# Two-layer transformer with attention, mixture-of-experts routing and a ternary-weight feed-forward

A Trainium2 kernel in raw Bass, and a series of changes to it. Each change is traced through the code, then its result is given.

The kernel builds a token table from the codebook, gathers rows into `resid`, runs two attention layers with a routed expert layer between them, and ends with a feed-forward block on ternary weights. Each engine runs its own instruction stream, and `skewed` unrolls the steps by two, so that `b` picks one of two buffer slots while several rows are in flight. In the last block vector normalises and quantizes a row, tensor multiplies it, scalar computes tanh and copies out of PSUM, and gpsimd forms the product `fp` and its quantized form `fpq`. Semaphores order the engines against each other: `seen(eng, s, i, k, per)` waits for `i * per + k`, and the local `then` helpers make vector wait for its own instruction. `CH` and `PR` are the numbers of chained vector instructions per row, shared with the waits on gpsimd.

## The inputs

The reference program's inputs, by name, type and shape:

~~~text
x: int32 [32, 128]
L0_tok_codebook: float32 [2048, 256]
L0_tok_W1: float32 [256, 1024]
L0_tok_b1: float32 [1024]
L0_tok_W2: float32 [1024, 256]
L0_tok_b2: float32 [256]
L0_attn_g_ln: float32 [256]
L0_attn_Wq: float32 [256, 256]
L0_attn_Wkv: float32 [256, 512]
L0_attn_Wo: float32 [256, 256]
L0_ffn_gate_w: float32 [8, 256]
L0_ffn_gate_bias: float32 [8]
L0_ffn_w1: float32 [8, 256, 256]
L0_ffn_w3: float32 [8, 256, 256]
L0_ffn_w2: float32 [8, 256, 256]
L0_ffn_sw1: float32 [512, 256]
L0_ffn_sw3: float32 [512, 256]
L0_ffn_sw2: float32 [256, 512]
L1_attn_w_attn: float32 [256, 768]
L1_attn_b_attn: float32 [768]
L1_attn_la_attn: float32 [256, 16]
L1_attn_lb_attn: float32 [16, 768]
L1_attn_w_proj: float32 [256, 256]
L1_attn_b_proj: float32 [256]
L1_attn_la_proj: float32 [256, 16]
L1_attn_lb_proj: float32 [16, 256]
L1_attn_kv_scale: float32 []
L1_attn_kv_zero_point: float32 []
L1_ffn_w_gate: float32 [1024, 256]
L1_ffn_w_up: float32 [1024, 256]
L1_ffn_w_down: float32 [256, 1024]
~~~

## The kernel

This version passes the check below. Parts that the changes do not touch are left out, as marked.

~~~python
from contextlib import ExitStack
import concourse.bass as bass
from concourse import mybir
F32 = mybir.dt.float32
BF16 = mybir.dt.bfloat16
U32 = mybir.dt.uint32
I32 = mybir.dt.int32
ALU = mybir.AluOpType
ACT = mybir.ActivationFunctionType
AX = mybir.AxisListType
P = 128
D = 256
KD = D // P
H = 16
DH = D // H
HPB = P // DH
SLOT = 32
EPS = 1e-5
ROUND = 1.5 * 2.0 ** 23
MASKED = -1e30
BIG = 1e30
def build(nc, x_t, codebook_t, tok_w1, tok_b1, tok_w2, tok_b2,
# ... lines 23 to 25 left out
    SEQ = x_t.shape[1]
    ROWS = codebook_t.shape[1]
    HID = tok_w1.shape[1]
    E = gate_wt.shape[1]
    EA = w13.shape[0]
    INTER = w2.shape[1]
    INNER = w_down.shape[0]
    RANK = la_attn_t.shape[0]
    KH, KI, KN = HID // P, INTER // P, INNER // P
    GS = 4
    GT = GS * P
    G = SEQ // GS
    TG = ROWS // 512
    NS = EA - E
    TOP = 2
    NT = TOP * SEQ + E
    FILLS = 8
    table = nc.dram_tensor("token_table", (ROWS, D), F32).ap()
    placed_x = nc.dram_tensor("placed_x", (NT * P, D), F32).ap()
    placed_y = nc.dram_tensor("placed_y", (NT * P, D), F32).ap()
    with ExitStack() as ctx:
        def sb(name, shape, dt=F32, at=None):
            return (at or ctx).enter_context(nc.sbuf_tensor(name, shape, dt))
        def sem(name):
            return ctx.enter_context(nc.semaphore(name))
        PS = ctx.enter_context(nc.psum_tensor("banks", [P, 8, 512], F32))
# ... lines 52 to 87 left out
        wscale = sb("wscale", [P, 4])
        winv = sb("winv", [P, 4])
        with ExitStack() as t_:
            cb = sb("cb", [P, KD, ROWS], at=t_)
# ... lines 92 to 102 left out
        with ExitStack() as a_:
# ... lines 104 to 112 left out
            V = sb("V", [P, 2, H, SLOT], at=a_)
# ... lines 114 to 120 left out
        with ExitStack() as m_:
# ... lines 122 to 128 left out
            with ExitStack() as s_:
# ... lines 130 to 133 left out
                PAD = SEQ // 2
# ... lines 135 to 138 left out
                selected = sb("selected", [P, SEQ, E], at=r_)
                per_token = sb("per_token", [P, SEQ], at=r_)
                counts = [sb(f"counts{i}", [P, PAD + SEQ, E], at=r_) for i in range(3)]
                tiles = [sb(f"tiles{i}", [P, E + E], at=r_) for i in range(3)]
                start = sb("start", [P, E], at=r_)
                place_f = sb("place_f", [P, SEQ, TOP], at=r_)
                tile_no = sb("tile_no", [P, NT], at=r_)
                beyond = scratch[:].rearrange("p a s e -> p (a s e)")[:, 0:NT * (E - 1)].rearrange("p (n e) -> p n e", e=E - 1)
                tile_expert_f = sb("tile_expert_f", [P, NT], at=r_)
            with ExitStack() as e_:
                ex = sb("ex", [P, 2, D], at=e_)
                exT = sb("exT", [P, 2, KD, P], at=e_)
                etanh = sb("etanh", [P, 2, INTER], at=e_)
                eact = sb("eact", [P, 2, INTER], at=e_)
                eh = sb("eh", [P, 2, INTER], at=e_)
                ehT = sb("ehT", [P, KI, P], at=e_)
                ey = sb("ey", [P, 2, D], at=e_)
        with ExitStack() as f_:
            fstats = sb("fstats", [P, 6], at=f_)
            fmv = sb("fmv", [P, 2, 2], at=f_)
            fvar = sb("fvar", [P, 2], at=f_)
            frstd = sb("frstd", [P, 2], at=f_)
            fxn = sb("fxn", [P, D], at=f_)
            fq = sb("fq", [P, 2, D], at=f_)
            fxT = sb("fxT", [P, KD, P], BF16, at=f_)
            fs = sb("fs", [P, 2, 6], at=f_)
            fm = sb("fm", [P, 2, 3], at=f_)
            ft = sb("ft", [P, INNER], at=f_)
            fh = sb("fh", [P, 2, INNER], at=f_)
            fu = sb("fu", [P, 2, INNER], at=f_)
            fp = sb("fp", [P, 2, INNER], at=f_)
            fpq = sb("fpq", [P, 2, INNER], at=f_)
            fpT = sb("fpT", [P, KN, P], BF16, at=f_)
        tok_first = sem("tok_first_loaded")
        tok_in, idx_in, attn_in, exp_in, ffn_in = (sem(f"{n}_loaded") for n in ("tok", "idx", "attn", "experts", "ffn"))
        consts = sem("consts_ready")
        prep = sem("prep_step")
        lora_psum = sem("lora_psum")
        lora_added = sem("lora_added")
        wsum_psum = sem("wsum_psum")
        weights_ready = sem("weights_ready")
        wst_summed = sem("wst_summed")
        wst_quantized = sem("wst_quantized")
        t_hid_psum, t_hid, t_row_psum, t_row = (sem(n) for n in ("t_hid_psum", "t_hid", "t_row_psum", "t_row"))
        t_store = [sem(f"table_stored{b}") for b in range(4)]
        gathered = [sem(f"gathered{b}") for b in range(2)]
        names = ("stats aggr var rstd xn xT_psum xT qk_psum q k_read k keys v_psum v_read v_ones v chain s_psum rmax shifted prob pT_psum pT"
                 " o_psum oraw o2_psum rden onrm oT_psum oT y_psum resid biased").split()
        A = [{n: sem(f"a{i}_{n}") for n in names if i or n not in ("k_read", "chain", "biased")} for i in range(2)]
        M = {n: sem(f"m_{n}") for n in ("stats aggr var rstd xn xT_psum xT route_psum route_exp route_max kept chain selected"
                                        " prefix_psum routed").split()}
        S = {n: sem(f"s_{n}") for n in "staged xT_psum xT up_psum tanh half hT down_psum resid".split()}
        T = {n: sem(f"t_{n}") for n in "xT_psum xT up_psum tanh half h hT_psum hT down_psum y".split()}
# ... lines 192 to 197 left out
        F = {n: sem(f"f_{n}") for n in ("stats aggr var rstd chain pchain fscale q q_psum xT up_psum tanh u half kept prod scales pq pq_psum pT"
                                        " down_psum resid").split()}
        stored = sem("out_stored")
        def seen(eng, s, i, k=1, per=1, n=SEQ):
            if isinstance(i, int) and not 0 <= i < n:
                return
            eng.wait_ge(s, i * per + k)
        def has(i, n=SEQ):
            return not isinstance(i, int) or 0 <= i < n
        def row(t, i):
            return t[:, i] if isinstance(i, int) else t[:, bass.ds(i, 1)].rearrange("p a d -> p (a d)")
        def pair(i):
            return i // 2
        def spread(v, n):
            return v.unsqueeze(2).broadcast_to([P, v.shape[1], n])
        def skewed(eng, step, n, before, behind):
            first = behind
            last = (n - before - first) // 2 * 2 + first
            for s in range(-before, first):
                step(s, s % 2)
            with eng.Fori(0, (last - first) // 2, 1) as j:
                for b in range(2):
                    step(j * 2 + (first + b), (first + b) % 2)
            for s in range(last, n + behind):
                step(s, s % 2)
        block = ctx.enter_context(nc.Block())
        def kt(a):
            return a.rearrange("(k p) n -> p k n", p=P)
        @block.sync
        def _(sp):
            cb_in = kt(codebook_t)
            sp.dma_start(tw1[:], kt(tok_w1)).then_inc(tok_first, 16)
            sp.dma_start(cb[:, :, 0:512], cb_in[:, :, 0:512]).then_inc(tok_first, 16)
            sp.dma_start(tb1[:], tok_b1).then_inc(tok_first, 16)
            sp.dma_start(tw2[:], kt(tok_w2)).then_inc(tok_in, 16)
            sp.dma_start(tb2[:], tok_b2).then_inc(tok_in, 16)
            sp.dma_start(cb[:, :, 512:], cb_in[:, :, 512:]).then_inc(tok_in, 16)
            sp.dma_start(idx[:], x_t).then_inc(idx_in, 16)
            for dst, src in ((ident, ident_in), (causal, causal_in), (own[0], own_in), (gln, g_ln), (bqk, b_qk), (bv, b_v),
                             (bproj, b_proj), (kvs, kv_scale), (kvz, kv_zero), (gbias, gate_bias), (rank, rank_in),
                             (earlier, earlier_in),
                             (la1, la_attn_t), (lb1, lb_attn), (la2, la_proj_t), (lb2, lb_proj)):
                sp.dma_start(dst[:], src).then_inc(attn_in, 16)
            for dst, src in ((wqkv[0], w_qkv0), (wout[0], w_out0), (wqkv[1], w_qkv1), (wout[1], w_proj), (gw, gate_wt)):
                sp.dma_start(dst[:], kt(src)).then_inc(attn_in, 16)
            for n in range(4 * TG):
                sp.wait_ge(t_row, n + 1)
                sp.dma_start(table[n * P:(n + 1) * P, :], trow[:, n % 4, :]).then_inc(t_store[n % 4], 16)
            sp.wait_ge(A[0]["resid"], SEQ)
            sp.dma_start(tile_no[:], tile_no_in).then_inc(tile_in[0], 16)
            sp.wait_ge(scattered, 16 * TOP * SEQ)
            sp.wait_ge(S["resid"], G * NS * GS)
            def tile_rows(dram, j):
                if isinstance(j, int):
                    return dram[j * P:(j + 1) * P, :]
                return dram[bass.ds(j * P, P), :]
            def tile_step(j, b):
                if has(j + 5, NT):
                    seen(sp, T["xT_psum"], j + 3, 1, 1, NT)
                    sp.dma_start(ex[:, 1 - b, :], tile_rows(placed_x, j + 5)).then_inc(tile_in[1 - b], 16)
                if has(j, NT):
                    seen(sp, T["y"], j, 1, 1, NT)
                    sp.dma_start(tile_rows(placed_y, j), ey[:, b, :]).then_inc(tile_out[b], 16)
            skewed(sp, tile_step, NT, 5, 2)
            with sp.Fori(0, SEQ, 1) as i:
                sp.wait_ge(F["resid"], i + 1)
                sp.dma_start(out[bass.ds(i, 1)].rearrange("a p d -> p (a d)"), row(resid, i)).then_inc(stored, 16)
            sp.wait_ge(stored, 16 * SEQ)
        ATTN_LOADS = 21 * 16
        CH, PR = 6, 5
        @block.gpsimd
        def _(pool):
            pool.memset(minus_half[:], -0.5).then_inc(consts, 1)
            pool.memset(ones[:], 1.0).then_inc(consts, 1)
            pool.memset(minus_round[:], -ROUND).then_inc(consts, 1)
            pool.memset(zeros[:], 0.0).then_inc(consts, 1)
            for n in range(2 * (KD + 1)):
                if 0 < n <= KD + 1:
                    pool.wait_ge(wst_summed, n)
                if n > KD + 1:
                    pool.wait_ge(wst_quantized, n - KD - 1)
                k = n % (KD + 1)
                if k < KD:
                    pool.dma_start(wst[:], w_gu[k * P:(k + 1) * P, :]).then_inc(ffn_in, 16)
                else:
                    pool.dma_start(wst[:].rearrange("p (k n) -> p k n", k=KN), kt(w_down)).then_inc(ffn_in, 16)
            pool.wait_ge(idx_in, 16)
            pool.wait_ge(consts, 1)
            for t in range(4):
                pool.wait_ge(t_store[t], 16 * TG)
            def gather(i):
                pool.indirect_dma_start(resid[:, i, :], None, table,
                                        bass.IndirectOffsetOnAxis(ap=idx[:, i:i + 1].bitcast(U32), axis=0)).then_inc(gathered[i % 2], 16)
            def attention(layer):
                a = A[layer]
                def step(s, b):
# ... lines 294 to 316 left out
                    if layer == 1 and has(s + 5):
                        for c in range(TOP):
                            pool.indirect_dma_start(yrow[:, 1 - b, c, :], None, placed_y,
                                                    bass.IndirectOffsetOnAxis(ap=place_now[:, 1 - b, c:c + 1].bitcast(U32), axis=0))\
                                .then_inc(y_gathered[1 - b], 16)
# ... lines 322 to 326 left out
            attention(0)
            for g in range(G):
                pool.wait_ge(M["var"], g + 1)
                if g:
                    pool.wait_ge(M["xn"], GS * g)
                pool.tensor_tensor(mrstd[:], mvar[:], minus_half[:], ALU.pow).then_inc(M["rstd"], 1)
            pool.wait_ge(M["routed"], 1)
            pool.wait_ge(M["kept"], G)
            pool.wait_ge(places_filled, 16 * FILLS)
            for s in range(SEQ):
                for c in range(TOP):
                    pool.indirect_dma_start(placed_x, bass.IndirectOffsetOnAxis(ap=place[:, s, c:c + 1].bitcast(U32), axis=0),
                                            mxn[:, s, :], None).then_inc(scattered, 16)
            for b in range(2):
                pool.wait_ge(tile_out[b], 16 * NT // 2)
            attention(1)
            def ffn_step(s, b):
                if has(s):
                    seen(pool, F["half"], s)
                    seen(pool, F["u"], s)
                    seen(pool, F["pq"], s - 2)
                    pool.tensor_tensor(fp[:, b, :], fh[:, b, :], fu[:, b, :], ALU.mult).then_inc(F["prod"], 1)
                if has(s - 1):
                    seen(pool, F["pchain"], s - 1, PR, PR)
                    seen(pool, F["pq_psum"], s - 3)
                if has(s + 3):
                    seen(pool, F["var"], s + 3)
                    seen(pool, F["chain"], s + 1, 1, CH)
                    pool.tensor_tensor(frstd[:, 1 - b:2 - b], fvar[:, 1 - b:2 - b], minus_half[:, 0:1], ALU.pow).then_inc(F["rstd"], 1)
                if has(s - 1):
                    pool.tensor_scalar(fpq[:, 1 - b, :], fp[:, 1 - b, :], fm[:, 1 - b, 2:3], ROUND, ALU.mult, ALU.add).then_inc(F["pq"], 1)
            skewed(pool, ffn_step, SEQ, 3, 3)
        @block.tensor
        def _(pe):
            def prepare():
                pe.wait_ge(attn_in, ATTN_LOADS)
                for n, (la, lb, k, lo, hi) in enumerate(((la1, lb1, 0, 0, 512), (la1, lb1, 0, 512, 768),
                                                         (la1, lb1, 1, 0, 512), (la1, lb1, 1, 512, 768),
                                                         (la2, lb2, 0, 0, 256), (la2, lb2, 1, 0, 256))):
                    if n >= 3:
                        pe.wait_ge(lora_added, n - 2)
                    pe.matmul(PS[:, 4 + n % 3, 0:hi - lo], la[:, k * P:(k + 1) * P], lb[:, lo:hi], start=True, stop=True).then_inc(lora_psum, 1)
            def weight_sums():
                pe.wait_ge(consts, 3)
                pe.wait_ge(wst_summed, 3)
                pe.matmul(PS[:, 7, 0:4], ones[:], wabs[:], start=True, stop=True).then_inc(wsum_psum, 1)
            pe.wait_ge(tok_first, 48)
            for t in range(TG):
                if t == 1:
                    prepare()
                for m in range(KH):
                    n = t * KH + m
                    if n >= 2:
                        pe.wait_ge(t_hid, n - 1)
                    if t == 1 and m == 6:
                        weight_sums()
# ... lines 383 to 517 left out
            def route_step(g, b):
                xn_turn(g + 1, 1 - b, M)
                route(g, b)
            skewed(pe, route_step, G, 1, 0)
            def prefixes():
                pe.wait_ge(M["selected"], 1)
                sel = selected[:].rearrange("p s e -> p (s e)")
                pe.matmul(PS[:, 4, 0:SEQ * E], earlier[:], sel, start=True, stop=True)
                pe.matmul(PS[:, 4, SEQ * E:2 * SEQ * E], ones[:], sel, start=True, stop=True).then_inc(M["prefix_psum"], 1)
# ... lines 527 to 602 left out
            def tile_step(j, b):
                tile_turn(j + 3, 1 - b)
                hidden_turn(j, b)
                tile_up(j + 2, b)
                tile_down(j, b)
# ... lines 608 to 628 left out
            def p_turn(s, b):
                if has(s):
                    seen(pe, F["pq"], s)
                    seen(pe, F["pT"], s - 1)
                    for k in range(KN):
                        mm = pe.transpose(PS[:, 5 + k // 4, k % 4 * P:(k % 4 + 1) * P], fpq[:, b, k * P:(k + 1) * P], ident[:])
                    mm.then_inc(F["pq_psum"], 1)
            def ffn_down(s):
# ... lines 637 to 642 left out
            def ffn_step(s, b):
                ffn_up(s + 1)
                ffn_down(s - 2)
                q_turn(s + 2, b)
                p_turn(s - 1, 1 - b)
            skewed(pe, ffn_step, SEQ, 2, 2)
        @block.scalar
        def _(act):
            act.wait_ge(tok_first, 48)
            def expert_loads():
                for e in range(EA):
                    act.dma_start(w13_sb[:, e], kt(w13[e])).then_inc(exp_in, 16)
                    act.dma_start(w2_sb[:, e], kt(w2[e])).then_inc(exp_in, 16)
# ... lines 656 to 672 left out
            def attention(layer):
                a = A[layer]
                def x_copy(s):
                    if has(s):
                        seen(act, a["xT_psum"], s)
                        nc.scalar.copy(xT[:].rearrange("p k n -> p (k n)"), PS[:, 6, 0:D]).then_inc(a["xT"], 1)
                def o_copy(s):
                    if has(s):
                        seen(act, a["oT_psum"], s)
                        seen(act, a["y_psum"], s - 1)
                        nc.scalar.copy(oT[:].rearrange("p k n -> p (k n)"), PS[:, 7, 0:D]).then_inc(a["oT"], 1)
# ... lines 684 to 689 left out
                def q_copy(s, b):
                    if has(s):
# ... lines 692 to 696 left out
                        else:
                            for k in range(KD):
                                ins = nc.scalar.activation(qT[:, b, k, :], PS[:, 6, k * P:(k + 1) * P], ACT.Identity,
                                                           bias=bq_scaled[:, k:k + 1], scale=DH ** -0.5)
                            ins.then_inc(a["q"], 1)
                def exps(s, b):
                    if has(s):
                        seen(act, a["shifted"], s)
                        v = prob[:, b].rearrange("p a n -> p (a n)")
                        nc.scalar.activation(v, v, ACT.Exp).then_inc(a["prob"], 1)
                def raw_copy(s):
                    if has(s):
                        seen(act, a["o_psum"], s)
                        seen(act, a["o2_psum"], s - 1)
                        nc.scalar.copy(oraw[:].rearrange("p a n -> p (a n)"), PS[:, 4, :]).then_inc(a["oraw"], 1)
# ... lines 712 to 732 left out
            def route_step(g, b):
                xT_copy(g, b, M)
                if has(g, G):
                    seen(act, M["xn"], g, GS, GS, G)
                    dst = mxn[:, g * GS:(g + 1) * GS] if isinstance(g, int) else mxn[:, bass.ds(g * GS, GS)]
                    nc.scalar.copy(dst.rearrange("p t d -> p (t d)"), staged[:, b].rearrange("p t d -> p (t d)")).then_inc(M["kept"], 1)
            skewed(act, route_step, G, 0, 2)
            def shared_step(g, b):
                if has(g, G):
                    for e in range(NS):
                        for h in range(KI):
# ... lines 744 to 747 left out
                            else:
                                seen(act, S["half"], g - 1, NS * KI - 1 + n, NS * KI, G)
                            nc.scalar.activation(tnh[:, h, :], PS[:, 2 * h], ACT.Tanh, scale=0.5).then_inc(S["tanh"], 1)
                        if e == 0:
                            xT_copy(g + 1, 1 - b, S)
# ... lines 753 to 760 left out
            def tile_copy(j, b):
                if has(j, NT):
                    seen(act, T["xT_psum"], j, 1, 1, NT)
                    seen(act, T["up_psum"], j - 2, 1, 1, NT)
                    nc.scalar.copy(exT[:, b].rearrange("p k n -> p (k n)"), PS[:, 2, 0:D]).then_inc(T["xT"], 1)
            def hidden_copy(j):
                if has(j, NT):
                    seen(act, T["hT_psum"], j, 1, 1, NT)
                    seen(act, T["down_psum"], j - 1, 1, 1, NT)
                    nc.scalar.copy(ehT[:].rearrange("p k n -> p (k n)"), PS[:, 3, 0:INTER]).then_inc(T["hT"], 1)
            def tile_tanh(j, b):
                if has(j, NT):
                    seen(act, T["up_psum"], j, 1, 1, NT)
                    seen(act, T["half"], j - 2, 1, 1, NT)
                    nc.scalar.activation(etanh[:, b, :], PS[:, b, 0:INTER], ACT.Tanh, scale=0.5).then_inc(T["tanh"], 1)
            def tile_step(j, b):
                tile_copy(j + 3, 1 - b)
                hidden_copy(j)
                tile_tanh(j + 2, b)
            act.wait_ge(S["resid"], G * NS * GS)
            skewed(act, tile_step, NT, 3, 2)
            act.wait_ge(T["y"], NT)
            attention(1)
            act.wait_ge(A[1]["resid"], SEQ)
            def fx_copy(s):
                if has(s):
                    seen(act, F["q_psum"], s)
                    seen(act, F["up_psum"], s - 1)
                    nc.scalar.activation(fxT[:].rearrange("p k n -> p (k n)"), PS[:, 4, 0:D], ACT.Identity, bias=minus_round[:, 0:1])\
                      .then_inc(F["xT"], 1)
            def ftanh(s, b):
                if has(s):
                    seen(act, F["up_psum"], s)
                    seen(act, F["scales"], s)
                    seen(act, F["half"], s - 1)
                    nc.scalar.activation(ft[:], PS[:, 0:2].rearrange("p a n -> p (a n)"), ACT.Tanh, scale=fs[:, b, 4:5]).then_inc(F["tanh"], 1)
            def fu_copy(s, b):
                if has(s):
                    seen(act, F["prod"], s - 2)
                    nc.scalar.copy(fu[:, b, :], PS[:, 2:4].rearrange("p a n -> p (a n)")).then_inc(F["u"], 1)
            def fp_copy(s):
                if has(s):
                    seen(act, F["pq_psum"], s)
                    seen(act, F["down_psum"], s - 1)
                    nc.scalar.activation(fpT[:].rearrange("p k n -> p (k n)"), PS[:, 5:7].rearrange("p a n -> p (a n)"), ACT.Identity,
                                         bias=minus_round[:, 0:1]).then_inc(F["pT"], 1)
            def ffn_step(s, b):
                ftanh(s + 1, 1 - b)
                fx_copy(s + 2)
                fu_copy(s + 1, 1 - b)
                fp_copy(s - 1)
            skewed(act, ffn_step, SEQ, 2, 2)
        @block.vector
        def _(dve):
            done = [0]
            def after_me(ins):
                done[0] += 1
                ins.then_inc(prep, 1)
                dve.wait_ge(prep, done[0])
            dve.wait_ge(attn_in, ATTN_LOADS)
            dve.tensor_copy(ident_b[:], ident[:])
            for c in range(4):
                dve.tensor_copy(causal_b[:, c, :], causal[:])
            dve.tensor_scalar(bq_scaled[:], bqk[:, 0:KD], DH ** -0.5, None, ALU.mult)
            after_me(dve.reciprocal(kvinv[:], kvs[:]))
            v = wst[:].rearrange("p (u n) -> p u n", u=2)
            dve.wait_ge(ffn_in, 16)
            dve.tensor_reduce(wabs[:, 0:2], v, AX.X, ALU.add, apply_absolute_value=True).then_inc(wst_summed, 1)
            def table_rows(t):
                dve.wait_ge(tok_in, 48)
                for n in range(4 * t, 4 * t + 4):
                    dve.wait_ge(t_row_psum, n + 1)
                    if n >= 4:
                        dve.wait_ge(t_store[n % 4], 16 * (n // 4))
                    dve.tensor_tensor(trow[:, n % 4, :], PS[:, 2 + n % 2, 0:D], tb2[:], ALU.add).then_inc(t_row, 1)
            table_rows(0)
            dve.tensor_scalar(own[1][:], own[0][:], kvs[:, 0:1], None, ALU.mult)
            for k in range(KD):
                dve.tensor_scalar(wqkv[0][:, k, :], wqkv[0][:, k, :], gln[:, k:k + 1], None, ALU.mult)
            for n, (w, k, lo, hi) in enumerate(((wqkv[1], 0, 0, 512), (wqkv[1], 0, 512, 768), (wqkv[1], 1, 0, 512),
                                                (wqkv[1], 1, 512, 768), (wout[1], 0, 0, 256), (wout[1], 1, 0, 256))):
                dve.wait_ge(lora_psum, n + 1)
                dve.scalar_tensor_tensor(w[:, k, lo:hi], PS[:, 4 + n % 3, 0:hi - lo], 2.0, w[:, k, lo:hi], ALU.mult, ALU.add)\
                   .then_inc(lora_added, 1)
            dve.wait_ge(ffn_in, 32)
            dve.tensor_reduce(wabs[:, 2:4], v, AX.X, ALU.add, apply_absolute_value=True).then_inc(wst_summed, 1)
            dve.wait_ge(wst_summed, 2)
            after_me(dve.tensor_tensor(wabs[:, 0:2], wabs[:, 0:2], wabs[:, 2:4], ALU.add))
            after_me(dve.memset(wabs[:, 3:4], 0.0))
            dve.wait_ge(ffn_in, 48)
            dve.tensor_reduce(wabs[:, 2:3], wst[:], AX.X, ALU.add, apply_absolute_value=True).then_inc(wst_summed, 1)
            dve.wait_ge(wsum_psum, 1)
            after_me(dve.tensor_scalar(wmean[:], PS[:, 7, 0:4], 1.0 / (D * INNER), EPS, ALU.mult, ALU.max))
            after_me(dve.reciprocal(wscale[:], wmean[:]))
            after_me(dve.reciprocal(winv[:], wscale[:]))
            def ternary(dst, src, which):
                after_me(dve.tensor_scalar(src, src, wscale[:, which:which + 1], ROUND, ALU.mult, ALU.add))
                after_me(dve.tensor_scalar(src, src, -ROUND, 1.0, ALU.add, ALU.min))
                return dve.tensor_scalar(dst, src, -1.0, None, ALU.max)
            for n in range(KD):
                if n:
                    table_rows(1)
                dve.wait_ge(ffn_in, 64 + 16 * n)
                after_me(ternary(wgu_q[:, n, 0:INNER], wst[:, 0:INNER], 0))
                ternary(wgu_q[:, n, INNER:], wst[:, INNER:], 1).then_inc(wst_quantized, 1)
            table_rows(2)
            dve.wait_ge(ffn_in, 96)
            ternary(wdn_q[:].rearrange("p k n -> p (k n)"), wst[:], 2).then_inc(weights_ready, 1)
            for t in range(3, TG):
                table_rows(t)
            def attention(layer):
                a = A[layer]
                if layer == 0:
                    for t in range(4):
                        dve.wait_ge(t_store[t], 16 * TG)
                dve.memset(V[:].rearrange("p b h n -> p (b h n)"), 1.0).then_inc(a["v_ones"], 1)
                dve.wait_ge(a["v_ones"], 1)
                def norm(s, b):
                    if has(s):
                        seen(dve, a["rstd"], s)
                        seen(dve, a["xT_psum"], s - 1)
                        dve.tensor_scalar(xn[:], row(resid, s), mv[:, b, 0:1], rstd[:, b:b + 1], ALU.subtract, ALU.mult).then_inc(a["xn"], 1)
# ... lines 883 to 902 left out
                def values(s, b):
                    if has(s) and layer == 0:
                        seen(dve, a["v_psum"], s)
                        dve.tensor_copy(kv[:, b, D:2 * D], PS[:, 7, 0:D]).then_inc(a["v_read"], 1)
                def fake_quant(s, b):
                    if has(s) and layer == 1:
# ... lines 909 to 912 left out
                        for k in range(KD):
                            ins = dve.tensor_scalar(kv[:, b, k * P:(k + 1) * P], PS[:, 6, D + k * P:D + (k + 1) * P],
                                                    bqk[:, KD + k:KD + k + 1], None, ALU.add)
                        ins.then_inc(a["k_read"], 1)
                        seen(dve, a["v_psum"], s)
# ... lines 918 to 923 left out
                        seen(dve, a["chain"], s, 2, 4)
                        dve.tensor_scalar(t, t, ROUND, -ROUND, ALU.add, ALU.add).then_inc(a["chain"], 1)
                        seen(dve, a["chain"], s, 3, 4)
                        dve.tensor_scalar(kv[:, b, 0:D], kv[:, b, 0:D], kvz[:, 0:1], None, ALU.subtract).then_inc(a["k"], 1)
                        dve.tensor_scalar(kv[:, b, D:2 * D], kv[:, b, D:2 * D], kvz[:, 0:1], kvs[:, 0:1],
                                          ALU.subtract, ALU.mult).then_inc(a["chain"], 1)
# ... lines 930 to 957 left out
                def moments_end(s, b):
                    if has(s):
# ... lines 960 to 963 left out
                        else:
                            dve.tensor_scalar(varp[:, b:b + 1], mv[:, b, 1:2], EPS, None, ALU.add).then_inc(a["var"], 1)
                def step(s, b):
                    if layer == 1:
# ... lines 968 to 982 left out
            def moments(g):
                if has(g, G):
                    for t in range(GS):
                        ins = dve.bn_stats(mstats[:, t, :], row(resid, g * GS + t))
                    ins.then_inc(M["stats"], 1)
            def moments_end(g, b):
                if has(g, G):
# ... lines 990 to 992 left out
                    seen(dve, M["aggr"], g, 1, 1, G)
                    dve.tensor_scalar(mvar[:], mmv[:, b, :, 1], EPS, None, ALU.add).then_inc(M["var"], 1)
            def norm(g, b):
                seen(dve, M["stats"], g + 1, 1, 1, G)
                if has(g, G):
                    seen(dve, M["rstd"], g, 1, 1, G)
                    seen(dve, M["xn"], g - 1, GS, GS, G)
                    seen(dve, M["xT_psum"], g - 2, KD, KD, G)
                    seen(dve, M["kept"], g - 2, 1, 1, G)
                    for t in range(GS):
                        dve.tensor_scalar(staged[:, b, t, :], row(resid, g * GS + t), mmv[:, b, t, 0:1], mrstd[:, t:t + 1],
                                          ALU.subtract, ALU.mult).then_inc(M["xn"], 1)
            def route_step(g, b):
                moments(g + 1)
                norm(g, b)
                moments_end(g + 1, 1 - b)
            skewed(dve, route_step, G, 1, 2)
            n_chain = [0]
            def then(ins):
                n_chain[0] += 1
                ins.then_inc(M["chain"], 1)
                dve.wait_ge(M["chain"], n_chain[0])
            def over(v, n=E):
                return spread(v, n)
            def each(v, n):
                return v.unsqueeze(1).broadcast_to([P, n, v.shape[1]])
            def total(dst, src):
                then(dve.tensor_reduce(dst, src, AX.X, ALU.add))
# ... lines 1021 to 1044 left out
            def count():
# ... lines 1046 to 1048 left out
                g_all = gate[:].rearrange("p c s -> p (c s)")
                then(dve.tensor_scalar(g_all, g_all, 0.5, None, ALU.mult))
                dve.wait_ge(M["prefix_psum"], 1)
                then(dve.tensor_copy(selected[:].rearrange("p s e -> p (s e)"), PS[:, 4, 0:SEQ * E]))
# ... lines 1053 to 1059 left out
            def set_places(upto):
                then(dve.tensor_scalar(tiles[0][:, E:], upto[:, PAD + SEQ - 1, :], 1.0 / P, (P / 2 - 0.5) / P, ALU.mult, ALU.add))
                then(dve.tensor_scalar(tiles[0][:, E:], tiles[0][:, E:], ROUND, -ROUND, ALU.add, ALU.add))
                t_at, d, flip = 0, 1, 1
                while d < E:
# ... lines 1065 to 1067 left out
                then(dve.tensor_tensor(start[:], ends[:, E:], tiles[0][:, E:], ALU.subtract))
                then(dve.tensor_scalar(start[:], start[:], float(P), None, ALU.mult))
                then(dve.tensor_tensor(biased, upto[:, PAD:, :], selected[:], ALU.add))
                then(dve.tensor_tensor(biased, biased, counts[0][:, PAD:, :], ALU.subtract))
# ... lines 1072 to 1080 left out
            def shared_add(g, e):
                if not has(g, G):
                    return
                for t in range(GS):
# ... lines 1085 to 1087 left out
                    dve.scalar_tensor_tensor(r, PS[:, 4 + t // 2, t % 2 * D:(t % 2 + 1) * D], 0.5, r,
                                             ALU.mult, ALU.add).then_inc(S["resid"], 1)
            dve.wait_ge(M["kept"], G)
            def stage(g, b):
                if has(g, G):
# ... lines 1093 to 1096 left out
            def shared_step(g, b):
# ... lines 1098 to 1100 left out
                if has(g, G):
                    for e in range(NS):
                        if first and e:
                            upto = count()
                        for h in range(KI):
                            n = e * KI + h
                            seen(dve, S["tanh"], g, n + 1, NS * KI, G)
                            dve.scalar_tensor_tensor(act_[:, h, :], tnh[:, h, :], 1.0, PS[:, 2 * h], ALU.add, ALU.mult).then_inc(S["half"], 1)
                            seen(dve, S["half"], g, n + 1, NS * KI, G)
# ... lines 1110 to 1122 left out
            def tile_hidden(j, b):
                if has(j, NT):
                    seen(dve, T["tanh"], j, 1, 1, NT)
                    dve.scalar_tensor_tensor(eact[:, b, :], etanh[:, b, :], 1.0, PS[:, b, 0:INTER], ALU.add, ALU.mult).then_inc(T["half"], 1)
                    seen(dve, T["half"], j, 1, 1, NT)
# ... lines 1128 to 1135 left out
            def tile_step(j, b):
                tile_hidden(j + 2, b)
                tile_result(j, b)
            skewed(dve, tile_step, NT, 3, 2)
            for b in range(2):
                dve.wait_ge(tile_out[b], 16 * NT // 2)
            attention(1)
            def ffn_moments(s, b):
                if has(s):
                    dve.bn_stats(fstats[:], row(resid, s)).then_inc(F["stats"], 1)
            def ffn_moments_end(s, b):
                if has(s):
                    dve.bn_aggr(fmv[:, b, :], fstats[:]).then_inc(F["aggr"], 1)
                    seen(dve, F["aggr"], s)
                    dve.tensor_scalar(fvar[:, b:b + 1], fmv[:, b, 1:2], EPS, None, ALU.add).then_inc(F["var"], 1)
            def ffn_quant(s, b):
                if not has(s):
                    return
                n = [0]
                def then(ins):
                    n[0] += 1
                    ins.then_inc(F["chain"], 1)
                    seen(dve, F["chain"], s, n[0], CH)
                seen(dve, F["rstd"], s)
                then(dve.tensor_scalar(fxn[:], row(resid, s), fmv[:, b, 0:1], frstd[:, b:b + 1], ALU.subtract, ALU.mult))
                then(dve.tensor_reduce(fs[:, b, 0:1], fxn[:], AX.X, ALU.max, apply_absolute_value=True))
                then(dve.tensor_scalar(fs[:, b, 1:2], fs[:, b, 0:1], EPS, 1.0 / 127.0, ALU.max, ALU.mult))
                then(dve.reciprocal(fs[:, b, 2:3], fs[:, b, 1:2]))
                seen(dve, F["q_psum"], s - 2)
                dve.tensor_scalar(fq[:, b, :], fxn[:], fs[:, b, 2:3], ROUND, ALU.mult, ALU.add).then_inc(F["q"], 1)
                then(dve.tensor_scalar(fs[:, b, 3:4], fs[:, b, 1:2], winv[:, 1:2], 0.5, ALU.mult, ALU.mult))
                then(dve.tensor_scalar(fs[:, b, 4:5], fs[:, b, 1:2], winv[:, 0:1], 0.5, ALU.mult, ALU.mult))
                assert n[0] == CH
                dve.tensor_scalar(fs[:, b, 5:6], fs[:, b, 4:5], fs[:, b, 3:4], 2.0, ALU.mult, ALU.mult).then_inc(F["scales"], 1)
            def ffn_half(s, b):
                seen(dve, F["stats"], s + 3)
                if has(s):
                    seen(dve, F["tanh"], s)
                    seen(dve, F["prod"], s - 2)
                    dve.scalar_tensor_tensor(fh[:, b, :], ft[:], 1.0, PS[:, 0:2].rearrange("p a n -> p (a n)"),
                                             ALU.add, ALU.mult).then_inc(F["half"], 1)
                    dve.tensor_copy(fm[:, b, 0:1], fs[:, b, 5:6]).then_inc(F["kept"], 1)
            def ffn_quant_hidden(s, b):
                if not has(s):
                    return
                n = [0]
                def then(ins):
                    n[0] += 1
                    ins.then_inc(F["pchain"], 1)
                    seen(dve, F["pchain"], s, n[0], PR)
                seen(dve, F["resid"], s - 2)
                seen(dve, F["pq"], s - 2)
                seen(dve, F["kept"], s)
                seen(dve, F["prod"], s)
                then(dve.tensor_reduce(fm[:, b, 1:2], fp[:, b, :], AX.X, ALU.max, apply_absolute_value=True))
                then(dve.tensor_scalar(fm[:, b, 1:2], fm[:, b, 1:2], fm[:, b, 0:1], EPS, ALU.mult, ALU.max))
                then(dve.tensor_scalar(fm[:, b, 1:2], fm[:, b, 1:2], 1.0 / 127.0, None, ALU.mult))
                then(dve.reciprocal(fm[:, b, 2:3], fm[:, b, 1:2]))
                then(dve.tensor_scalar(fm[:, b, 2:3], fm[:, b, 2:3], fm[:, b, 0:1], None, ALU.mult))
                assert n[0] == PR
            def ffn_add(s, b):
                if has(s):
                    seen(dve, F["down_psum"], s)
                    dve.tensor_scalar(fm[:, b, 1:2], fm[:, b, 1:2], winv[:, 2:3], None, ALU.mult).then_inc(F["fscale"], 1)
                    seen(dve, F["fscale"], s)
                    dve.scalar_tensor_tensor(row(resid, s), PS[:, 7, 0:D], fm[:, b, 1:2], row(resid, s), ALU.mult, ALU.add).then_inc(F["resid"], 1)
            def ffn_step(s, b):
                ffn_half(s, b)
                ffn_quant(s + 2, b)
                ffn_moments_end(s + 3, 1 - b)
                ffn_quant_hidden(s - 1, 1 - b)
                ffn_add(s - 2, b)
                ffn_moments(s + 4, b)
            skewed(dve, ffn_step, SEQ, 4, 2)
def _inputs(v):
    import numpy as np
    f = {k: np.asarray(a) for k, a in v.items()}
    def rows(a):
        return np.broadcast_to(np.asarray(a).reshape(1, -1), (P, np.asarray(a).size))
    def cols(a):
        return np.asarray(a).reshape(-1, P).T
    def experts(a, b):
        return np.concatenate([a.transpose(0, 2, 1), b.transpose(0, 2, 1)], axis=2)
    inter = f["L0_ffn_w1"].shape[1]
    sw1, sw3 = (f[n].reshape(-1, inter, D) for n in ("L0_ffn_sw1", "L0_ffn_sw3"))
    sw2 = f["L0_ffn_sw2"].reshape(D, -1, inter).transpose(1, 2, 0)
    n_exp = f["L0_ffn_gate_w"].shape[0]
    at = np.arange(P)
    return {
        "x_t": f["x"].T,
        "codebook_t": f["L0_tok_codebook"].T,
        "tok_w1": f["L0_tok_W1"],
        "tok_b1": cols(f["L0_tok_b1"]),
        "tok_w2": f["L0_tok_W2"],
        "tok_b2": rows(f["L0_tok_b2"]),
        "g_ln": cols(f["L0_attn_g_ln"]),
        "w_qkv0": np.concatenate([f["L0_attn_Wq"], f["L0_attn_Wkv"]], axis=1),
        "w_out0": f["L0_attn_Wo"],
        "gate_wt": f["L0_ffn_gate_w"].T,
        "gate_bias": rows(f["L0_ffn_gate_bias"]),
        "w13": np.concatenate([experts(f["L0_ffn_w1"], f["L0_ffn_w3"]), experts(sw1, sw3)]),
        "w2": np.concatenate([f["L0_ffn_w2"].transpose(0, 2, 1), sw2]),
        "w_qkv1": f["L1_attn_w_attn"],
        "b_qk": cols(f["L1_attn_b_attn"][:2 * D]),
        "b_v": rows(f["L1_attn_b_attn"][2 * D:]),
        "la_attn_t": f["L1_attn_la_attn"].T,
        "lb_attn": f["L1_attn_lb_attn"],
        "w_proj": f["L1_attn_w_proj"],
        "b_proj": rows(f["L1_attn_b_proj"]),
        "la_proj_t": f["L1_attn_la_proj"].T,
        "lb_proj": f["L1_attn_lb_proj"],
        "kv_scale": rows(f["L1_attn_kv_scale"]),
        "kv_zero": rows(f["L1_attn_kv_zero_point"]),
        "w_gu": np.concatenate([f["L1_ffn_w_gate"].T, f["L1_ffn_w_up"].T], axis=1),
        "w_down": f["L1_ffn_w_down"].T,
        "ident_in": np.eye(P, dtype=np.float32),
        "causal_in": np.where(at[None, :] > at[:, None], np.float32(MASKED), np.float32(0)),
        "own_in": (at[:, None] // DH == np.arange(HPB)).astype(np.float32),
        "rank_in": np.tile(np.arange(n_exp, 0, -1, dtype=np.float32), (P, 1)),
        "earlier_in": (at[:, None] < at[None, :]).astype(np.float32),
        "tile_no_in": np.tile(np.arange(2 * f["x"].shape[0] + n_exp, dtype=np.float32), (P, 1)),
    }
def kernel(**inputs):
# ... lines 1259 to 1263 left out
    args = [nc.dram_tensor(n, a.shape, mybir.dt.from_np(a.dtype), kind="ExternalInput").ap() for n, a in arrays.items()]
    n_seq, length = inputs["x"].shape
    out = nc.dram_tensor("out_0", (n_seq, length, D), F32, kind="ExternalOutput").ap()
# ... lines 1267 to 1270 left out
~~~

## The check

Each version is built for the chip and then run in the instruction-level simulator with its race detector on. The run must end, and the outputs must be finite and agree with the reference within bounds. A version can fail by a data race (a PSUM bank conflict among them), a semaphore race, a deadlock, NaN or inf, wrong values, a read of memory that it has not written, or a refusal by the build. The simulator fills memory that was never written with NaN and refuses most reads of bytes that still belong to an earlier tile.

## Change 1, to the kernel above

~~~diff
--- before.py
+++ after.py
@@ -1196,7 +1196,7 @@
             def ffn_add(s, b):
                 if has(s):
                     seen(dve, F["down_psum"], s)
-                    dve.tensor_scalar(fm[:, b, 1:2], fm[:, b, 1:2], winv[:, 2:3], None, ALU.mult).then_inc(F["fscale"], 1)
+                    dve.tensor_scalar(fm[:, b, 1:2], fm[:, b, 1:2], winv[:, 2:3], 1.0 / 127.0, ALU.mult, ALU.mult).then_inc(F["fscale"], 1)
                     seen(dve, F["fscale"], s)
                     dve.scalar_tensor_tensor(row(resid, s), PS[:, 7, 0:D], fm[:, b, 1:2], row(resid, s), ALU.mult, ALU.add).then_inc(F["resid"], 1)
             def ffn_step(s, b):
~~~

In `ffn_add`, the multiplication of `fm[:, b, 1:2]` by `winv[:, 2:3]` gains a second factor, `1.0 / 127.0`, in the same instruction. Two things are to be checked: whether `fm[:, b, 1:2]` as `ffn_quant_hidden` leaves it still lacks that factor, and whether the wait on `F["fscale"]` orders the scaled column before the `scalar_tensor_tensor` that reads it.

`ffn_quant_hidden` writes column 1 of `fm` three times under `then`: the absolute maximum of `fp`, that maximum times `fm[:, b, 0:1]` floored at `EPS` (call it m), and then `tensor_scalar(fm[:, b, 1:2], fm[:, b, 1:2], 1.0 / 127.0, None, ALU.mult)`. The two later instructions write column 2 only. The column therefore arrives in `ffn_add` as m/127 and already carries the factor.

The integers in `fpq` are `fp` times column 2, which is `fm[:, b, 0:1]` divided by m/127. One integer step is thus worth m/127, and the row needs m × `winv[:, 2:3]` / 127. The edited instruction produces m × `winv[:, 2:3]` / 16129.

`F["fscale"]` rises by one per row, and `seen(dve, F["fscale"], s)` waits for s + 1, so the `scalar_tensor_tensor` reads the finished column. The order holds and the value does not: every row of `resid` receives 1/127 of the feed-forward term, and these rows are what `sp` stores to `out`.

Verdict: it gives wrong values.

Result: the version gave wrong values.

~~~text
output 0 (32, 128, 256): relative error 1.300e-01 (under 2e-2 is asked for); farthest at (20, 7, 75): -25.179424285888672 for 31.273469924926758
~~~

## Change 2, to the kernel above

~~~diff
--- before.py
+++ after.py
@@ -1174,7 +1174,7 @@
                     seen(dve, F["prod"], s - 2)
                     dve.scalar_tensor_tensor(fh[:, b, :], ft[:], 1.0, PS[:, 0:2].rearrange("p a n -> p (a n)"),
                                              ALU.add, ALU.mult).then_inc(F["half"], 1)
-                    dve.tensor_copy(fm[:, b, 0:1], fs[:, b, 5:6]).then_inc(F["kept"], 1)
+                    dve.tensor_copy(fm[:, b, 0:1], fs[:, b, 4:5]).then_inc(F["kept"], 1)
             def ffn_quant_hidden(s, b):
                 if not has(s):
                     return
~~~

In `ffn_half`, the copy into `fm[:, b, 0:1]` now takes column 4 of `fs` instead of column 5. Two things are to be checked: whether `fs[:, b, 4:5]` holds the whole scale that `ffn_quant_hidden` and `ffn_add` need for the product in `fp`, and whether that column is complete when copied and not rewritten by `ffn_quant` before then.

Column 4 is written as `fs[:, b, 1:2]` × `winv[:, 0:1]` × 0.5, the gate half alone. Column 5 is 2 × column 4 × column 3, which adds the up half, `fs[:, b, 1:2]` × `winv[:, 1:2]`. `fp` is `fh` times `fu`, and both come from unscaled PSUM sums, so its scale needs both halves. Column 4 lacks the factor `fs[:, b, 1:2]` × `winv[:, 1:2]`.

In `ffn_quant_hidden`, column 2 of `fm` divides `fm[:, b, 0:1]` by a maximum that contains it, so above the `EPS` floor the factor cancels in `fpq`. Column 1 keeps it, and `ffn_add` multiplies the down product by that column. The term added to `resid` is off by the factor 1 / (`fs[:, b, 1:2]` × `winv[:, 1:2]`). A normalised row of 256 values has maximum at most 16, so `fs[:, b, 1:2]` is at most 16/127, and the mean absolute weight in `winv` multiplies it.

The column is complete: its `then` wait precedes `F["scales"]`, which precedes `F["tanh"]`, and `ffn_half(s, b)` is issued before `ffn_quant(s + 2, b)`. A finished but wrong scale reaches the output.

Verdict: it gives wrong values.

Result: the version gave wrong values.

~~~text
output 0 (32, 128, 256): relative error 2.947e+01 (under 2e-2 is asked for); farthest at (8, 92, 171): -14493.7734375 for -156.20401000976562
~~~

## Change 3, to the kernel above

~~~diff
--- before.py
+++ after.py
@@ -349,12 +349,11 @@
                 if has(s - 1):
                     seen(pool, F["pchain"], s - 1, PR, PR)
                     seen(pool, F["pq_psum"], s - 3)
+                    pool.tensor_scalar(fpq[:, 1 - b, :], fp[:, 1 - b, :], fm[:, 1 - b, 2:3], ROUND, ALU.mult, ALU.add).then_inc(F["pq"], 1)
                 if has(s + 3):
                     seen(pool, F["var"], s + 3)
                     seen(pool, F["chain"], s + 1, 1, CH)
                     pool.tensor_tensor(frstd[:, 1 - b:2 - b], fvar[:, 1 - b:2 - b], minus_half[:, 0:1], ALU.pow).then_inc(F["rstd"], 1)
-                if has(s - 1):
-                    pool.tensor_scalar(fpq[:, 1 - b, :], fp[:, 1 - b, :], fm[:, 1 - b, 2:3], ROUND, ALU.mult, ALU.add).then_inc(F["pq"], 1)
             skewed(pool, ffn_step, SEQ, 3, 3)
         @block.tensor
         def _(pe):
~~~

In gpsimd's `ffn_step`, the `tensor_scalar` that writes `fpq` now directly follows its `F["pchain"]` and `F["pq_psum"]` waits, ahead of the `frstd` block. Two things are to be checked: whether those two waits alone cover all that it reads from `fp` and `fm` and overwrites in `fpq`, and whether `F["rstd"]` still reaches `ffn_quant` without a cycle of waits between gpsimd and vector.

`fp[:, 1 - b, :]` for row s - 1 was written by gpsimd one step earlier and raised `F["prod"]`. `ffn_quant_hidden` waits on that count before its `tensor_reduce`, and its fifth `then` completes `fm[:, 1 - b, 2:3]`. The wait for (s - 1) × 5 + 5 on `F["pchain"]` therefore covers both inputs. It also covers the Trainium skill's GPSIMD rule that consecutive Pool instructions are no barrier between cores. The previous reader of this `fpq` slot is the transpose of row s - 3, whose last instruction raises `F["pq_psum"]`. The next write of the `fp` slot, for row s + 1, still waits on `F["pq"]` of s - 1.

The `F["pchain"]` and `F["pq_psum"]` waits already stood ahead of the `frstd` block, so `F["rstd"]` gains one instruction in front of it and no wait. Vector's step s needs `F["rstd"]` of s + 2, from gpsimd's step s - 1. That step asks vector for `F["half"]` of s - 1, `F["pchain"]` of s - 2, `F["var"]` of s + 2 and `F["chain"]` of s, all issued by vector's step s - 1. The dependence runs backwards through the steps and closes no circle.

Verdict: it passes the check.

Result: the version passed the check.
